# A change to a kernel

A Trainium2 kernel in Tile for eight cores. Each change is traced through the code before it is run; then its result is given, and at the end why.

## The inputs

From the reference program:

~~~python
kernel_name = 'mk_decoder_postln_d1_seqx_r2_c735e5'
~~~

The reference program's inputs, by name, type and shape, before any split over the cores:

~~~text
x: bfloat16 [16, 224, 512]
ctx_1024: bfloat16 [16, 750, 512]
L0_attn_Wq: bfloat16 [32, 32]
L0_attn_Wk: bfloat16 [32, 32]
L0_attn_Wv: bfloat16 [32, 32]
L0_attn_Wu: bfloat16 [512, 512]
L0_attn_bu: bfloat16 [512]
L0_xattn_Wq: bfloat16 [512, 512]
L0_xattn_bq: bfloat16 [512]
L0_xattn_Wk: bfloat16 [512, 512]
L0_xattn_bk: bfloat16 [512]
L0_xattn_Wv: bfloat16 [512, 512]
L0_xattn_bv: bfloat16 [512]
L0_ffn_wf: bfloat16 [512, 512]
L0_ffn_uf: bfloat16 [512, 512]
L0_ffn_bf: bfloat16 [512]
L0_ffn_wi: bfloat16 [512, 512]
L0_ffn_ui: bfloat16 [512, 512]
L0_ffn_bi: bfloat16 [512]
L0_ffn_wc: bfloat16 [512, 512]
L0_ffn_uc: bfloat16 [512, 512]
L0_ffn_bc: bfloat16 [512]
L0_ffn_wo: bfloat16 [512, 512]
L0_ffn_uo: bfloat16 [512, 512]
L0_ffn_bo: bfloat16 [512]
L0_ffn_in_c: bfloat16 [512]
~~~

## The kernel

This version passes the check below.

~~~python
from contextlib import ExitStack
import concourse.bass as bass
import concourse.tile as tile
from concourse import mybir
from concourse.kernels.custom_comms.mesh import tile_mesh_alltoall_device
from concourse.libnrt import PhysicalAddress, get_dma_mask_from_physical, logical_to_physical_core_id
F32 = mybir.dt.float32
BF = mybir.dt.bfloat16
AF = mybir.ActivationFunctionType
ALU = mybir.AluOpType
AX = mybir.AxisListType
GROUPS = [list(range(8))]
NEG = -1.0e30
D = 512
B = 224
HB = 112
T2 = 750
NB = 28
NENG = 8
def to_rank0(arm):
    dst = logical_to_physical_core_id(arm.logical - arm.logical % 8, arm.node_id_4)
    mask = get_dma_mask_from_physical(arm.pa.phys, dst)
    eng = [e for e in range(16) if mask >> e & 1][:NENG]
    assert len(eng) == NENG
    pa = PhysicalAddress.from_phys(dst)
    return pa.pnc, pa.rid, sum(1 << e for e in eng)
def input_shard_spec():
    return {}
def kernel(tc, ins, outs):
    nc = tc.nc
    out = outs[0]
    pid = nc.partition_id()
    pe, dve, act, pool = nc.tensor, nc.vector, nc.scalar, nc.gpsimd
    with (
        tc.sbuf_pool(name="consts", bufs=1) as cp,
        tc.sbuf_pool(name="work", bufs=2) as wp,
        tc.psum_pool(name="ps_s", bufs=2) as ps_s,
        tc.psum_pool(name="ps_m", bufs=2) as ps_m,
        tc.psum_pool(name="ps_z", bufs=1) as ps_z,
    ):
        early = ExitStack()
        ep = early.enter_context(tc.sbuf_pool(name="early", bufs=1))
        x = ins["x"]
        ctx = ins["ctx_1024"]
        dma = nc.sync
        def sb(shape, name, dt=BF, **kw):
            return cp.tile(shape, dt, name=name, **kw)
        xT = [sb([128, 4, 240], f"xT{p}") for p in range(2)]
        xn = [sb([128, 2, D], f"xn{p}") for p in range(2)]
        cT = [ep.tile([128, 4, 752], BF, name=f"cT{p}") for p in range(2)]
        cn = [ep.tile([128, 6, D], BF, name=f"cn{p}") for p in range(2)]
        def load_x(p):
            row = pid + 8 * p
            dma.dma_start_transpose(
                out=xT[p][:, :, 0:B], in_=x[bass.ds(row, 1), :, :].rearrange("o b d -> (o b) d")
            )
            dma.dma_start(
                out=xn[p][0:HB], in_=x[bass.ds(row, 1), :, :].rearrange("o (h p) d -> (o p) h d", p=HB)
            )
            for h in range(2):
                dma.dma_start(out=xn[p][HB:HB + 1, h, :], in_=ins["L0_attn_bu"][:].unsqueeze(0))
        def load_ctx_t(p):
            src = ctx[bass.ds(pid + 8 * p, 1), :, :].rearrange("o b d -> (o b) d")
            dma.dma_start_transpose(out=cT[p][:, :, 0:736], in_=src[0:736, :])
            dma.dma_start_transpose(out=cT[p][:, :, 736:752], in_=src[734:750, :])
        def load_ctx_n(p):
            src = ctx[bass.ds(pid + 8 * p, 1), :, :].rearrange("o b d -> (o b) d")
            dma.dma_start(out=cn[p][:, 0:5, :], in_=src[0:640, :].rearrange("(k p) d -> p k d", p=128))
            dma.dma_start(out=cn[p][0:110, 5, :], in_=src[640:750, :])
        slot = {"L0_attn_Wu": "sA", "L0_ffn_wo": "sA", "L0_xattn_Wq": "sB", "L0_ffn_uo": "sB"}
        def load_wT(name):
            t = sb([128, 4, D], "T_" + name, tag=slot.get(name, "T_" + name))
            dma.dma_start_transpose(out=t[:], in_=ins[name][:, :])
            return t
        def load_w(name):
            t = sb([128, 4, D], "N_" + name, tag=slot.get(name, "N_" + name))
            dma.dma_start(out=t[:], in_=ins[name][:, :].rearrange("(k p) d -> p k d", p=128))
            return t
        def load_col(name):
            t = sb([128, 4], "C_" + name)
            with nc.allow_non_contiguous_dma(reason="small bias"):
                dma.dma_start(out=t[:], in_=ins[name][:].rearrange("(k p) -> p k", p=128))
            return t
        w3 = sb([32, 3, 32], "w3")
        load_x(0)
        for i, n in enumerate(("L0_attn_Wq", "L0_attn_Wk", "L0_attn_Wv")):
            nc.scalar.dma_start(out=w3[:, i, :], in_=ins[n][:, :])
        wuT = load_wT("L0_attn_Wu")
        wq = load_w("L0_xattn_Wq")
        wk = load_w("L0_xattn_Wk")
        bq = load_col("L0_xattn_bq")
        load_x(1)
        gb = [load_col("L0_ffn_b" + g) for g in "ifc"]
        inc = load_col("L0_ffn_in_c")
        load_ctx_t(0)
        x1s = [[sb([128, D], f"x1_{p}{i}") for i in range(2)] for p in range(2)]
        for p in range(2):
            for i in range(2):
                dma.dma_start(out=x1s[p][i][HB:HB + 1, :], in_=ins["L0_xattn_bv"][:].unsqueeze(0))
        load_ctx_n(0)
        wvT = load_wT("L0_xattn_Wv")
        gW = [load_wT("L0_ffn_w" + g) for g in "ifc"]
        gU = [load_wT("L0_ffn_u" + g) for g in "ifc"]
        load_ctx_n(1)
        bo = sb([1, D], "bo")
        dma.dma_start(out=bo[:], in_=ins["L0_ffn_bo"][:].unsqueeze(0))
        load_ctx_t(1)
        onesr = sb([1, 128], "onesr")
        dve.memset(onesr[:], 1.0)
        warm = sb([1, 8], "warm")
        act.activation(warm[:], onesr[:, 0:8], AF.Exp)
        ident = sb([128, 128], "ident")
        pool.memset(ident[:], 0.0)
        pool.affine_select(out=ident[:], in_=ident[:], pattern=[[-1, 128]], base=0, channel_multiplier=1,
                           compare_op=ALU.not_equal, fill=1.0)
        id4 = sb([32, 4, 32], "id4")
        dve.memset(id4[:], 0.0)
        dve.tensor_copy(id4[:], ident[0:32, 0:32].unsqueeze(1).to_broadcast([32, 4, 32]))
        maskS = sb([HB, 4, HB], "maskS")
        dve.memset(maskS[:], 0.0)
        pool.affine_select(out=maskS[:], in_=maskS[:], pattern=[[0, 4], [-1, HB]], base=0, channel_multiplier=1,
                           compare_op=ALU.is_ge, fill=NEG)
        oh = sb([128, 4, 128], "oh")
        dve.memset(oh[:], 0.0)
        for r in range(4):
            pool.affine_select(out=oh[32 * r:32 * r + 32], in_=oh[32 * r:32 * r + 32], pattern=[[-1, 4], [0, 128]],
                               base=0, channel_multiplier=1, compare_op=ALU.not_equal, fill=1.0)
        identb = sb([128, 128], "identb")
        pool.memset(identb[:], 0.0)
        pool.affine_select(out=identb[:], in_=identb[:], pattern=[[-1, 128]], base=0, channel_multiplier=1,
                           compare_op=ALU.not_equal, fill=1.0)
        pool.affine_select(out=identb[:, 0:HB], in_=identb[:, 0:HB], pattern=[[0, HB]], base=-HB, channel_multiplier=1,
                           compare_op=ALU.not_equal, fill=1.0)
        mhalf = sb([128, 2], "mhalf", F32)
        dve.memset(mhalf[:], -0.5)
        xo, qT, yT, PT0, PT1, q2T, UT, nm = [], [], [], [], [], [], [], []
        for p in range(2):
            xo.append(ep.tile([HB, 2, 16, 33], BF, name=f"xo{p}"))
            dve.memset(xo[p][:, :, :, 32:33], 1.0)
            dve.memset(xT[p][:, :, B:240], 0.0)
            qT.append(sb([128, 4, 240], f"qT{p}"))
            dve.memset(qT[p][:, :, B:240], 0.0)
            PT0.append(ep.tile([HB, 2, 16, 128], BF, name=f"PT0{p}"))
            dve.memset(PT0[p][:, :, :, HB:128], 0.0)
            PT1.append(sb([HB, 16, 128], f"PT1{p}"))
            dve.memset(PT1[p][:, :, HB:128], 0.0)
            nm.append(sb([HB, 2, 4, 32], f"nm{p}"))
            dve.memset(nm[p][:], 0.0)
            for lst, nme in ((yT, "yT"), (q2T, "q2T"), (UT, "UT")):
                ts = []
                for i in range(2):
                    t = sb([128, 4, 128], f"{nme}{p}{i}")
                    dve.memset(t[:, :, HB:128], 0.0)
                    ts.append(t)
                lst.append(ts)
        zi = [0]
        zfree = [True]
        def misc(name, dt=F32, n=512, z=False):
            if z and zfree[0]:
                zi[0] ^= 1
                return ps_z.tile([128, n], dt, name=name, tag=f"Z{zi[0]}")
            return ps_m.tile([128, n], dt, name=name, tag="misc")
        def stile(name):
            return ps_s.tile([128, 2, 512], F32, name=name, tag="S")
        wqr = sb([32, 4, 32], "wqr")
        dve.tensor_copy(wqr[:], w3[:, 0, :].unsqueeze(1).to_broadcast([32, 4, 32]))
        aq = sb([128, 128], "aq")
        wv4 = sb([128, 128], "wv4")
        dve.memset(aq[:], 0.0)
        dve.memset(wv4[:], 0.0)
        pt = misc("pa")
        pe.matmul(pt[:, 0:32], lhsT=wqr[:].rearrange("p r c -> p (r c)"), rhs=w3[:, 1, :], start=True, stop=True)
        for r in range(4):
            q = slice(32 * r, 32 * r + 32)
            (dve.tensor_scalar if r % 2 else lambda o, i, s, _, __: act.activation(o, i, AF.Copy, scale=s))(
                aq[q, q], pt[q, 0:32], float(D) ** -0.5, None, ALU.mult)
        pt = misc("pv")
        pe.matmul(pt[:, 0:32], lhsT=id4[:].rearrange("p r c -> p (r c)"), rhs=w3[:, 2, :], start=True, stop=True)
        for r in range(4):
            q = slice(32 * r, 32 * r + 32)
            dve.tensor_copy(wv4[q, q], pt[q, 0:32])
        wvu = sb([128, 4, D], "wvu")
        def fold_self():
            for g in range(4):
                pt = misc("pvu", z=True)
                pe.matmul(pt[:], lhsT=wv4[:], rhs=wuT[:, g, :], start=True, stop=True)
                act.copy(wvu[:, g, :], pt[:])
                yield
        wa = sb([128, 4, D], "wa")
        bqk = sb([128, 4], "bqk", F32)
        def fold_xattn():
            for dc in range(4):
                pt = misc("pwa", z=True)
                for k in range(4):
                    pe.matmul(pt[:], lhsT=wq[:, k, dc * 128:dc * 128 + 128], rhs=wk[:, k, :], start=(k == 0), stop=(k == 3))
                act.copy(wa[:, dc, :], pt[:])
                yield
            pt = misc("pbq", z=True)
            for dc in range(4):
                for k in range(4):
                    pe.matmul(pt[:, dc:dc + 1], lhsT=wk[:, k, dc * 128:dc * 128 + 128], rhs=bq[:, k:k + 1],
                              start=(k == 0), stop=(k == 3))
            dve.tensor_copy(bqk[:], pt[:, 0:4])
        gbs = sb([128, 3, 4], "gbs", F32)
        GS = (2.0, 2.0, 4.0)
        def prep_gates():
            for q in range(3):
                tc.keep_in_program_order(pool.tensor_scalar(gbs[:, q, :], gb[q][:], GS[q], None, ALU.mult))
            tc.keep_in_program_order(dve.tensor_scalar(gU[2][:], gU[2][:], 2.0, None, ALU.mult))
        last_pow = {}
        def layernorm(dst, src, tag):
            st = wp.tile([HB, 6], F32, name="st_" + tag)
            mv = wp.tile([HB, 2], F32, name="mv_" + tag)
            rs = wp.tile([HB, 1], F32, name="rs_" + tag)
            dve.bn_stats(st[:], src)
            dve.bn_aggr(mv[:], st[:])
            dve.tensor_scalar(rs[:], mv[:, 1:2], 1e-5, None, ALU.add)
            last_pow[tag] = pool.tensor_tensor(rs[:], rs[:], mhalf[0:HB, 0:1], ALU.pow)
            if tag == "a":
                dve.tensor_scalar(dst, src, mv[:, 0:1], rs[:], ALU.subtract, ALU.mult)
            else:
                nb = wp.tile([HB, 1], F32, name="nb_" + tag)
                dve.scalar_tensor_tensor(nb[:], mv[:, 0:1], -1.0, rs[:], ALU.mult, ALU.mult)
                act.activation(dst, src, AF.Identity, bias=nb[:], scale=rs[:])
        snd = [sb([128, 8, 4, NB], f"snd{p}", tag=f"snd{p}") for p in range(2)]
        rcv = [sb([128, 8, 4, NB], f"rcv{p}") for p in range(2)]
        def self_attention(p, z, side=iter(())):
            pool.tensor_copy(xo[p][:, :, :, 0:32], xn[p][0:HB].rearrange("p i (h c) -> p i h c", c=32))
            for gg in range(2):
                pt = misc("pq", z=z)
                for g2 in range(2):
                    pe.matmul(pt[:, g2 * B:(g2 + 1) * B], lhsT=aq[:], rhs=xT[p][:, gg * 2 + g2, 0:B], start=True, stop=True)
                act.copy(qT[p][:, gg * 2:gg * 2 + 2, 0:B], pt[:, 0:2 * B].rearrange("p (g b) -> p g b", g=2))
                yield
            nmp = wp.tile([HB, 2, 4, 4], F32, name="nmp")
            nmT = wp.tile([128, 2, HB], BF, name="nmT")
            def row_max(ib, jb, u):
                S = stile("S")
                diag = ib == jb
                if diag:
                    for r2 in range(2):
                        pe.matmul(S[:, r2, 0:448], lhsT=ident[0:HB, :], rhs=maskS[:].rearrange("p g j -> p (g j)"),
                                  start=True, stop=False, skip_group_check=True)
                for g in range(4):
                    for r2 in range(2):
                        q = slice(32 * (2 * u + r2), 32 * (2 * u + r2) + 32)
                        pe.matmul(S[:, r2, g * HB:(g + 1) * HB],
                                  lhsT=qT[p][q, g, ib * HB:ib * HB + 128],
                                  rhs=xT[p][q, g, jb * HB:(jb + 1) * HB],
                                  start=(not diag and g == 0), stop=True, skip_group_check=True)
                sv = S[0:HB, :, 0:448].rearrange("p r (g j) -> p r g j", g=4)
                dst = nm[p][:, 0, 2 * u:2 * u + 2, 0:4] if ib == 0 else nmp[:, jb, 2 * u:2 * u + 2, :]
                dve.tensor_reduce(dst, sv, axis=AX.X, op=ALU.max, negate=True)
            def max_T(ib):
                if ib:
                    dve.tensor_tensor(nm[p][:, 1, :, 0:4], nmp[:, 0], nmp[:, 1], ALU.min)
                ptb = misc("pnm", BF, 1024, z=z)
                pe.transpose(ptb[:, 0:HB], nm[p][:, ib].rearrange("p r g -> p (r g)"), ident[0:HB, 0:HB])
                dve.tensor_copy(nmT[:, ib, :], ptb[:, 0:HB])
            def exps(ib, jb, u):
                S = stile("S2")
                for g in range(4):
                    for r2 in range(2):
                        q = slice(32 * (2 * u + r2), 32 * (2 * u + r2) + 32)
                        pe.matmul(S[:, r2, g * HB:(g + 1) * HB],
                                  lhsT=xT[p][q, g, jb * HB:jb * HB + 128],
                                  rhs=qT[p][q, g, ib * HB:(ib + 1) * HB],
                                  start=(g == 0), stop=False, skip_group_check=True)
                    for r2 in range(2):
                        q = slice(32 * (2 * u + r2), 32 * (2 * u + r2) + 32)
                        pe.matmul(S[:, r2, g * HB:(g + 1) * HB], lhsT=oh[q, g, :], rhs=nmT[q, ib, :],
                                  start=False, stop=True, skip_group_check=True)
                sv = S[0:HB, :, 0:448].rearrange("p r (g j) -> p r g j", g=4)
                if jb == 0:
                    dst = PT0[p][:, ib, 8 * u:8 * u + 8, 0:HB]
                else:
                    dst = PT1[p][:, 8 * u:8 * u + 8, 0:HB]
                act.activation(dst.rearrange("p (r g) i -> p r g i", r=2), sv, AF.Exp)
                if ib == jb:
                    pool.affine_select(out=dst, in_=dst, pattern=[[0, 8], [1, HB]], base=0, channel_multiplier=-1,
                                       compare_op=ALU.is_ge, fill=0.0)
            def values(ib):
                Y = stile("Y")
                for r in range(4):
                    for g in range(4):
                        h, q = 4 * g + r, 4 * r + g
                        o = Y[:, h // 8, (h % 8) * 33:(h % 8) * 33 + 33]
                        first = r == 0 and g in (0, 2)
                        pe.matmul(o, lhsT=PT0[p][:, ib, q, :], rhs=xo[p][:, 0, h, :],
                                  start=first, stop=(ib == 0), skip_group_check=True)
                        if ib:
                            pe.matmul(o, lhsT=PT1[p][:, q, :], rhs=xo[p][:, 1, h, :],
                                      start=False, stop=True, skip_group_check=True)
                yv = Y[0:HB, :, 0:264].rearrange("p t (h c) -> p t h c", c=33)
                rec = wp.tile([HB, 2, 8], F32, name="rec")
                dve.reciprocal(rec[:], yv[:, :, :, 32])
                yn = wp.tile([HB, 2, 8, 32], BF, name="yn")
                dve.tensor_tensor(yn[:], yv[:, :, :, 0:32], rec[:].unsqueeze(3).to_broadcast([HB, 2, 8, 32]), ALU.mult)
                ptb = misc("pyt", BF, 1024, z=z)
                ynf = yn[:].rearrange("p t h c -> p (t h c)")
                for g in range(4):
                    pe.transpose(ptb[:, g * HB:(g + 1) * HB], ynf[:, g * 128:(g + 1) * 128], ident[0:HB, 0:HB])
                act.copy(yT[p][ib][:, :, 0:HB], ptb[:, 0:4 * HB].rearrange("p (g b) -> p g b", g=4))
            row_max(0, 0, 0)
            yield
            row_max(0, 0, 1)
            yield
            row_max(1, 1, 0)
            max_T(0)
            yield
            row_max(1, 1, 1)
            yield
            exps(0, 0, 0)
            yield
            row_max(1, 0, 0)
            yield
            exps(0, 0, 1)
            yield
            row_max(1, 0, 1)
            yield
            max_T(1)
            values(0)
            yield
            for jb in (1, 0):
                for u in range(2):
                    exps(1, jb, u)
                    yield
                    next(side, None)
                    yield
            values(1)
            yield
        def out_proj(p, ib, z):
            pt = misc("po", z=z)
            pe.matmul(pt[:], lhsT=identb[0:HB + 1, :], rhs=xn[p][0:HB + 1, ib, :], start=True, stop=False)
            for g in range(4):
                pe.matmul(pt[:], lhsT=yT[p][ib][:, g, :], rhs=wvu[:, g, :], start=False, stop=(g == 3))
            layernorm(x1s[p][ib][0:HB, :], pt[0:HB, :], "a")
        def cross_attention(p, ib, z=False):
            x1 = x1s[p][ib]
            x1T = wp.tile([128, 4, HB], BF, name="x1T")
            ptb = misc("pxt", BF, 1024, z=z)
            for k in range(4):
                pe.transpose(ptb[:, k * HB:(k + 1) * HB], x1[0:HB, k * 128:(k + 1) * 128], ident[0:HB, 0:HB])
            act.copy(x1T[:], ptb[:, 0:4 * HB].rearrange("p (k b) -> p k b", k=4))
            yield
            pt = misc("pq2", z=z)
            for dc in range(4):
                for k in range(4):
                    pe.matmul(pt[:, dc * HB:(dc + 1) * HB], lhsT=wa[:, k, dc * 128:(dc + 1) * 128], rhs=x1T[:, k, :],
                              start=(k == 0), stop=(k == 3))
            qt = q2T[p][ib]
            dve.tensor_tensor(qt[:, :, 0:HB], pt[:, 0:4 * HB].rearrange("p (k b) -> p k b", k=4),
                              bqk[:].unsqueeze(2).to_broadcast([128, 4, HB]), ALU.add)
            yield
            S = stile("Sx")
            for k in range(4):
                pe.matmul(S[:, 0, :], lhsT=qt[:, k, :], rhs=cT[p][:, k, 0:512], start=(k == 0), stop=(k == 3), skip_group_check=True)
                pe.matmul(S[:, 1, 0:224], lhsT=qt[:, k, :], rhs=cT[p][:, k, 512:736], start=(k == 0), stop=(k == 3), skip_group_check=True)
                pe.matmul(S[:, 1, 224:238], lhsT=qt[:, k, :], rhs=cT[p][:, k, 738:752], start=False, stop=(k == 3), skip_group_check=True)
            sv = S[0:HB].rearrange("p t j -> p (t j)")[:, 0:T2]
            nmx = wp.tile([HB, 1], F32, name="nmx")
            dve.tensor_reduce(nmx[:], sv, axis=AX.X, op=ALU.max, negate=True)
            P = wp.tile([HB, 768], BF, name="P")
            sm = wp.tile([HB, 1], F32, name="sm")
            act.activation(P[:, 0:T2], sv, AF.Exp, bias=nmx[:], accum_out=sm[:])
            rr = wp.tile([HB, 1], F32, name="rr")
            dve.reciprocal(rr[:], sm[:])
            dve.tensor_scalar(P[:, 0:T2], P[:, 0:T2], rr[:], None, ALU.mult)
            yield
            ptb = misc("pR", BF, 1024, z=z)
            for c in range(6):
                w = 128 if c < 5 else 110
                pe.transpose(ptb[0:w, c * HB:(c + 1) * HB], P[:, c * 128:c * 128 + w], ident[0:HB, 0:HB])
            PT2 = wp.tile([128, 6, HB], BF, name="PT2")
            dve.tensor_copy(PT2[:, 0:3, :], ptb[:, 0:3 * HB].rearrange("p (k b) -> p k b", k=3))
            act.copy(PT2[:, 3:5, :], ptb[:, 3 * HB:5 * HB].rearrange("p (k b) -> p k b", k=2))
            dve.tensor_copy(PT2[0:110, 5, :], ptb[0:110, 5 * HB:6 * HB])
            yield
            pt = misc("pu", z=z)
            for dc in range(4):
                for c in range(6):
                    w = 128 if c < 5 else 110
                    pe.matmul(pt[:, dc * HB:(dc + 1) * HB], lhsT=cn[p][0:w, c, dc * 128:(dc + 1) * 128], rhs=PT2[0:w, c, :],
                              start=(c == 0), stop=(c == 5))
            act.copy(UT[p][ib][:, :, 0:HB], pt[:, 0:4 * HB].rearrange("p (g b) -> p g b", g=4))
            yield
            pt = misc("pxo", z=z)
            pe.matmul(pt[:], lhsT=identb[0:HB + 1, :], rhs=x1[0:HB + 1, :], start=True, stop=False)
            for k in range(4):
                pe.matmul(pt[:], lhsT=UT[p][ib][:, k, :], rhs=wvT[:, k, :], start=False, stop=(k == 3))
            x2 = wp.tile([HB, D], BF, name="x2")
            layernorm(x2[:], pt[0:HB, :], "b")
            yield
            ptb = misc("px2", BF, 1024, z=z)
            for k in range(4):
                pe.transpose(ptb[:, k * HB:(k + 1) * HB], x2[:, k * 128:(k + 1) * 128], ident[0:HB, 0:HB])
            act.copy(snd[p][:, 4 * ib:4 * ib + 4].rearrange("p s k b -> p k s b"),
                     ptb[:, 0:4 * HB].rearrange("p (k s b) -> p k s b", k=4, s=4))
            yield
        def exchange(p):
            tc.hold_ready_signals(GROUPS, last_pow["b"].ins)
            tile_mesh_alltoall_device(
                tc,
                rcv[p][:].rearrange("p r k b -> p r (k b)"),
                snd[p][:].rearrange("p r k b -> p r (k b)"),
                replica_groups=GROUPS,
            )
        XP = [sb([128, 2, 6, 8, NB], f"XP{p}") for p in range(2)]
        def gate_inputs(p, t0, t1):
            n = (t1 - t0) * NB
            ts = slice(t0, t1)
            for hf in range(2):
                for q in range(3):
                    pt = misc("pg")
                    for o2 in range(2):
                        oc = 2 * hf + o2
                        for k in range(4):
                            pe.matmul(pt[:, o2 * n:(o2 + 1) * n], lhsT=gW[q][:, k, oc * 128:(oc + 1) * 128],
                                      rhs=rcv[p][:, ts, k, :], start=(k == 0), stop=(k == 3))
                    if q == 1:
                        for o2 in range(2):
                            act.activation(XP[p][:, hf, q * 2 + o2, ts, :].rearrange("p t b -> p (t b)"), pt[:, o2 * n:(o2 + 1) * n],
                                           AF.Identity, bias=gbs[:, q, 2 * hf + o2:2 * hf + o2 + 1], scale=GS[q])
                    else:
                        dve.scalar_tensor_tensor(
                            XP[p][:, hf, q * 2:q * 2 + 2, ts, :].rearrange("p o t b -> p o (t b)"),
                            pt[:, 0:2 * n].rearrange("p (o n) -> p o n", o=2), GS[q],
                            gbs[:, q, 2 * hf:2 * hf + 2].unsqueeze(2).to_broadcast([128, 2, n]), ALU.mult, ALU.add)
                    yield
        state = {}
        def scan_init():
            for hf in range(2):
                G = wp.tile([128, 4, 2, NB], F32, name=f"G{hf}")
                sbf = wp.tile([128, 2, NB], BF, name=f"sb{hf}")
                src = inc[:, 2 * hf:2 * hf + 2].unsqueeze(2).to_broadcast([128, 2, NB])
                tc.keep_in_program_order(dve.tensor_scalar(G[:, 3], src, 2.0, None, ALU.mult))
                tc.keep_in_program_order(dve.tensor_scalar(sbf[:], src, 2.0, None, ALU.mult))
                state[hf] = (G, sbf)
        def scan(p):
            for t in range(8):
                Z = [ps_z.tile([128, 512], F32, name=f"Zs{hf}", tag=f"Z{hf}")[:, 0:6 * NB].rearrange("p (q b) -> p q b", b=NB)
                     for hf in range(2)]
                for hf in range(2):
                    pe.matmul(Z[hf], lhsT=ident[:], rhs=XP[p][:, hf, :, t, :], start=True, stop=False, skip_group_check=True)
                def mm(hf, ks, qs=range(3)):
                    for q in qs:
                        for o2 in range(2):
                            oc = 2 * hf + o2
                            for k in ks:
                                pe.matmul(Z[hf][:, q * 2 + o2, :], lhsT=gU[q][:, k, oc * 128:(oc + 1) * 128],
                                          rhs=state[k // 2][1][:, k % 2, :], start=False, stop=(k == 3), skip_group_check=True)
                mm(0, (0, 1))
                mm(1, (0, 1), (0,))
                mm(0, (2, 3))
                mm(1, (0, 1), (1, 2))
                mm(1, (2, 3))
                for hf in range(2):
                    G = state[hf][0]
                    act.activation(G[:, 0:3], Z[hf].rearrange("p (q o) b -> p q o b", q=3), AF.Tanh, scale=0.25)
                    ab = wp.tile([128, 2, 2, NB], F32, name=f"ab{hf}")
                    dve.scalar_tensor_tensor(ab[:].rearrange("p q o b -> p (q o b)"), G[:, 0:2].rearrange("p q o b -> p (q o b)"), 1.0,
                                             G[:, 2:4].rearrange("p q o b -> p (q o b)"), ALU.add, ALU.mult)
                    Gn = wp.tile([128, 4, 2, NB], F32, name=f"G{hf}")
                    sbf = wp.tile([128, 2, NB], BF, name=f"sb{hf}")
                    dve.scalar_tensor_tensor(sbf[:], ab[:, 1], 0.5, ab[:, 0], ALU.mult, ALU.add)
                    if p == 0 or t < 7:
                        dve.scalar_tensor_tensor(Gn[:, 3], ab[:, 1], 0.5, ab[:, 0], ALU.mult, ALU.add)
                    state[hf] = (Gn, sbf)
                yield
        rp = {}
        def repack(p):
            rp[p] = sb([128, 4, 8, NB], f"rp{p}")
            pool.tensor_copy(rp[p][:], rcv[p][:].rearrange("p t k b -> p k t b"))
        H = []
        def rows(rt, k):
            return rp[rt // 2][:, k, (rt % 2) * 4:(rt % 2) * 4 + 4, :].rearrange("p t b -> p (t b)")
        def out_pre(p):
            repack(p)
            H.append(stile("H"))
            yield
            for rt in (2 * p, 2 * p + 1):
                hv = H[p][:, rt % 2, 0:448].rearrange("p (t o b) -> p t o b", t=4, o=4)
                for oc in range(4):
                    for k in range(4):
                        pe.matmul(hv[:, :, oc, :], lhsT=woT[:, k, oc * 128:(oc + 1) * 128], rhs=rows(rt, k),
                                  start=(oc == 0 and k == 0), stop=(k == 3), skip_group_check=True)
                    yield
        Y = {}
        def residual(rt):
            yp = misc("yp") if rt < 2 else ps_z.tile([128, 512], F32, name="yp", tag=f"Z{3 - rt}")
            Y[rt] = yp
            for k in range(4):
                pe.matmul(yp[0:HB, k * 128:(k + 1) * 128], lhsT=rows(rt, k), rhs=ident[:],
                          start=(k == 0), stop=False, skip_group_check=True)
        def seq(*gens):
            for g in gens:
                yield from g
        def call(f, *a):
            f(*a)
            yield
        def run(*pairs, until=None):
            live = [[g, n] for g, n in pairs]
            while live:
                if until:
                    for _ in range(until[1]):
                        next(until[0], None)
                for e in list(live):
                    for _ in range(e[1]):
                        if next(e[0], live) is live:
                            live.remove(e)
                            break
        head = self_attention(0, False)
        for _ in range(4):
            next(head)
        run((head, 1), (seq(fold_self(), fold_xattn()), 1))
        woT = load_wT("L0_ffn_wo")
        uoT = load_wT("L0_ffn_uo")
        side = seq(call(out_proj, 1, 0, True), cross_attention(1, 0, True))
        filler = self_attention(1, True, side)
        run(
            (seq(call(out_proj, 0, 0, False), cross_attention(0, 0)), 1),
            (seq(call(out_proj, 0, 1, False), cross_attention(0, 1)), 1),
            until=(filler, 2),
        )
        exchange(0)
        zfree[0] = False
        prep_gates()
        scan_init()
        for _ in gate_inputs(0, 0, 2):
            pass
        def second():
            yield from filler
            a = side
            b = seq(call(out_proj, 1, 1, False), cross_attention(1, 1))
            for _ in a:
                yield
                if next(b, a) is a:
                    break
                yield
            yield from b
            exchange(1)
            tc.keep_in_program_order(dve.tensor_scalar(uoT[:], uoT[:], 0.5, None, ALU.mult))
            yield
            yield from out_pre(0)
            yield from gate_inputs(1, 0, 2)
        run((scan(0), 1), (seq(gate_inputs(0, 2, 4), gate_inputs(0, 4, 8)), 3), (second(), 3))
        run((scan(1), 1), (seq(gate_inputs(1, 2, 4), gate_inputs(1, 4, 8)), 3), (out_pre(1), 1))
        early.close()
        with tc.sbuf_pool(name="outp", bufs=1) as op:
            every = op.tile([HB, 4, 8, D], BF, name="every")
            cu = ps_z.tile([128, 512], F32, name="cu", tag="Z0")[:, 0:4 * NB].rearrange("p (o b) -> p o b", o=4)
            for oc in range(4):
                pe.matmul(cu[:, oc, :], lhsT=bo[:, oc * 128:(oc + 1) * 128], rhs=onesr[:, 0:NB],
                          start=(oc == 0), stop=False, skip_group_check=True)
            for k in range(4):
                for oc in range(4):
                    pe.matmul(cu[:, oc, :], lhsT=uoT[:, k, oc * 128:(oc + 1) * 128], rhs=state[k // 2][1][:, k % 2, :],
                              start=False, stop=(k == 3), skip_group_check=True)
            cs = sb([128, 4, NB], "cs", F32)
            dve.tensor_copy(cs[:], cu)
            with tc.collective(replica_groups=GROUPS, shared_outs=[every[:]], sems=4) as cc:
                for rt in range(4):
                    if rt == 0:
                        for r in range(4):
                            residual(r)
                    nh = 2 if rt == 0 else 1
                    no = 4 // nh
                    hv = H[rt // 2][:, rt % 2, 0:448].rearrange("p (t n) -> p t n", t=4)
                    hs = wp.tile([128, 4, 4, NB], F32, name="hs")
                    hh = wp.tile([128, 4, 4, NB], BF, name="hh")
                    st = wp.tile([HB, nh, 6], F32, name=f"st_c{nh}")
                    for i in range(nh):
                        o = slice(i * no, (i + 1) * no)
                        n = slice(i * no * NB, (i + 1) * no * NB)
                        dve.tensor_tensor(hs[:, :, o, :].rearrange("p t o b -> p t (o b)"), hv[:, :, n],
                                          cs[:, o, :].rearrange("p o b -> p (o b)").unsqueeze(1).to_broadcast([128, 4, no * NB]),
                                          ALU.add)
                        act.activation(hh[:, o].rearrange("p o t b -> p t o b"), hs[:, :, o, :], AF.Tanh)
                        for oc in range(o.start, o.stop):
                            pe.matmul(Y[rt][0:HB, oc * 128:(oc + 1) * 128], lhsT=hh[:, oc].rearrange("p t b -> p (t b)"),
                                      rhs=ident[:], start=False, stop=True, skip_group_check=True)
                        dve.bn_stats(st[:, i, :], Y[rt][0:HB, i * no * 128:(i + 1) * no * 128])
                    mv = wp.tile([HB, 2], F32, name="mv_c")
                    rs = wp.tile([HB, 1], F32, name="rs_c")
                    nb = wp.tile([HB, 1], F32, name="nb_c")
                    dve.bn_aggr(mv[:], st[:].rearrange("p h s -> p (h s)"))
                    pool.tensor_scalar(rs[:], mv[:, 1:2], 1e-5, None, ALU.add)
                    pool.tensor_tensor(rs[:], rs[:], mhalf[0:HB, 0:1], ALU.pow)
                    fin = wp.tile([HB, D], BF, name=f"fin{rt}")
                    dve.scalar_tensor_tensor(nb[:], mv[:, 0:1], -1.0, rs[:], ALU.mult, ALU.mult)
                    act.activation(fin[:], Y[rt][0:HB, :], AF.Identity, bias=nb[:], scale=rs[:])
                    for arm in tc.SwitchCoreId([mybir.EngineType.Pool, mybir.EngineType.SP]):
                        rank = arm.logical % 8
                        to, rid, mask = to_rank0(arm)
                        cc.remote_dma(every[:, rt, rank], fin[:], remote_sem=cc.sems[rt], pid=to, routing_id=rid,
                                      dma_engine_mask=mask)
                        if rank == 0:
                            cc.wait_inc(cc.sems[rt], 8 * NENG, acquire=[every[:, rt]])
                            for t4 in range(4):
                                dma.dma_start(
                                    out=out[rt * 4 + t4, :, :].rearrange("(r b) d -> b r d", b=NB),
                                    in_=every[t4 * NB:(t4 + 1) * NB, rt],
                                )
~~~

## The check

Each version is built for the chip and then run in the instruction-level simulator with its race detector on. The run must end, and the outputs must be finite and agree with the reference within bounds. A version can fail by a data race, a semaphore race, a deadlock, NaN or inf, wrong values, a read of memory that it has not written, or a refusal by the build. The simulator fills memory that was never written with NaN and refuses most reads of bytes that still belong to an earlier tile. Tile gives a tile its slot at its first write; tiles of one tag take their slots in the order in which the code first writes them, while other ready work may be reordered; a deadlock over slots is found when the kernel is built. The race detector takes semaphore waits and drains, with what follows from them, as order. Queue order serves between TensorE's matmuls and transposes, except in the row-tile case below; on another engine it does not order a compute instruction's write after an earlier compute instruction's read, whatever the distance. It also counts as data races, when nothing orders them, two engines on one PSUM bank and 32-partition quadrant, reads included; two matmuls from different row tiles of one tiling mode into one bank and quadrant; and two Pool instructions in which different Q7 cores both read or both write the same 16 partitions, the cores being counted from each operand's start partition. A wait on an engine's compute instruction covers its earlier compute instructions. Most reads of SBUF or PSUM bytes last written under another tensor's name are refused, padding included.

## Change 1, to the kernel above

~~~diff
--- before.py
+++ after.py
@@ -214,7 +214,7 @@
             rs = wp.tile([HB, 1], F32, name="rs_" + tag)
             dve.bn_stats(st[:], src)
             dve.bn_aggr(mv[:], st[:])
-            dve.tensor_scalar(rs[:], mv[:, 1:2], 1e-5, None, ALU.add)
+            pool.tensor_scalar(rs[:], mv[:, 1:2], 1e-5, None, ALU.add)
             last_pow[tag] = pool.tensor_tensor(rs[:], rs[:], mhalf[0:HB, 0:1], ALU.pow)
             if tag == "a":
                 dve.tensor_scalar(dst, src, mv[:, 0:1], rs[:], ALU.subtract, ALU.mult)
@@ -487,11 +487,16 @@
                     yield
         Y = {}
         def residual(rt):
-            yp = misc("yp") if rt < 2 else ps_z.tile([128, 512], F32, name="yp", tag=f"Z{3 - rt}")
-            Y[rt] = yp
+            if rt == 0:
+                Y[rt] = [misc("yp")[0:HB, 0:256], misc("yp")[0:HB, 0:256]]
+            elif rt < 3:
+                Y[rt] = [ps_z.tile([128, 512], F32, name="yp", tag=f"Z{2 - rt}")[0:HB, :]]
+            else:
+                Y[rt] = [misc("yp")[0:HB, :]]
+            n = 4 // len(Y[rt])
             for k in range(4):
-                pe.matmul(yp[0:HB, k * 128:(k + 1) * 128], lhsT=rows(rt, k), rhs=ident[:],
-                          start=(k == 0), stop=False, skip_group_check=True)
+                pe.matmul(Y[rt][k // n][:, k % n * 128:(k % n + 1) * 128], lhsT=rows(rt, k), rhs=ident[:],
+                          start=(k % n == 0), stop=False, skip_group_check=True)
         def seq(*gens):
             for g in gens:
                 yield from g
@@ -530,6 +535,8 @@
             pass
         def second():
             yield from filler
+            tc.keep_in_program_order(dve.tensor_scalar(uoT[:], uoT[:], 0.5, None, ALU.mult))
+            yield
             a = side
             b = seq(call(out_proj, 1, 1, False), cross_attention(1, 1))
             for _ in a:
@@ -539,7 +546,6 @@
                 yield
             yield from b
             exchange(1)
-            tc.keep_in_program_order(dve.tensor_scalar(uoT[:], uoT[:], 0.5, None, ALU.mult))
             yield
             yield from out_pre(0)
             yield from gate_inputs(1, 0, 2)
@@ -561,7 +567,7 @@
             with tc.collective(replica_groups=GROUPS, shared_outs=[every[:]], sems=4) as cc:
                 for rt in range(4):
                     if rt == 0:
-                        for r in range(4):
+                        for r in range(3):
                             residual(r)
                     nh = 2 if rt == 0 else 1
                     no = 4 // nh
@@ -577,9 +583,9 @@
                                           ALU.add)
                         act.activation(hh[:, o].rearrange("p o t b -> p t o b"), hs[:, :, o, :], AF.Tanh)
                         for oc in range(o.start, o.stop):
-                            pe.matmul(Y[rt][0:HB, oc * 128:(oc + 1) * 128], lhsT=hh[:, oc].rearrange("p t b -> p (t b)"),
+                            pe.matmul(Y[rt][i][:, (oc - o.start) * 128:(oc - o.start + 1) * 128], lhsT=hh[:, oc].rearrange("p t b -> p (t b)"),
                                       rhs=ident[:], start=False, stop=True, skip_group_check=True)
-                        dve.bn_stats(st[:, i, :], Y[rt][0:HB, i * no * 128:(i + 1) * no * 128])
+                        dve.bn_stats(st[:, i, :], Y[rt][i])
                     mv = wp.tile([HB, 2], F32, name="mv_c")
                     rs = wp.tile([HB, 1], F32, name="rs_c")
                     nb = wp.tile([HB, 1], F32, name="nb_c")
@@ -588,16 +594,23 @@
                     pool.tensor_tensor(rs[:], rs[:], mhalf[0:HB, 0:1], ALU.pow)
                     fin = wp.tile([HB, D], BF, name=f"fin{rt}")
                     dve.scalar_tensor_tensor(nb[:], mv[:, 0:1], -1.0, rs[:], ALU.mult, ALU.mult)
-                    act.activation(fin[:], Y[rt][0:HB, :], AF.Identity, bias=nb[:], scale=rs[:])
+                    act.activation(fin[:, 0:D // nh], Y[rt][0], AF.Identity, bias=nb[:], scale=rs[:])
+                    if nh == 2:
+                        dve.tensor_scalar(fin[:, D // 2:D], Y[rt][1], mv[:, 0:1], rs[:], ALU.subtract, ALU.mult)
+                        residual(3)
                     for arm in tc.SwitchCoreId([mybir.EngineType.Pool, mybir.EngineType.SP]):
                         rank = arm.logical % 8
-                        to, rid, mask = to_rank0(arm)
-                        cc.remote_dma(every[:, rt, rank], fin[:], remote_sem=cc.sems[rt], pid=to, routing_id=rid,
-                                      dma_engine_mask=mask)
-                        if rank == 0:
-                            cc.wait_inc(cc.sems[rt], 8 * NENG, acquire=[every[:, rt]])
-                            for t4 in range(4):
-                                dma.dma_start(
-                                    out=out[rt * 4 + t4, :, :].rearrange("(r b) d -> b r d", b=NB),
-                                    in_=every[t4 * NB:(t4 + 1) * NB, rt],
-                                )
+                        if rank:
+                            to, rid, mask = to_rank0(arm)
+                            cc.remote_dma(every[:, rt, rank], fin[:], remote_sem=cc.sems[rt], pid=to, routing_id=rid,
+                                          dma_engine_mask=mask)
+                            continue
+                        if rt == 0:
+                            cc.wait_entry_barrier(synchronizes=[every[:]])
+                        dma.dma_start(out=out[rt * 4:rt * 4 + 4, 0:NB, :], in_=fin[:].rearrange("(t b) d -> t b d", t=4))
+                        cc.wait_inc(cc.sems[rt], 7 * NENG, acquire=[every[:, rt]])
+                        for t4 in range(4):
+                            dma.dma_start(
+                                out=out[rt * 4 + t4, NB:, :].rearrange("(r b) d -> b r d", b=NB),
+                                in_=every[t4 * NB:(t4 + 1) * NB, rt, 1:8],
+                            )
~~~

### Trace

1. The diff in order.
 - `layernorm`: the add of 1e-5 into `rs` moves from DVE to Pool (SBUF only).
 - `residual`: `Y[rt]` becomes a list. rt 0 takes two `misc` tiles, rt 1 takes Z1, rt 2 takes Z0, rt 3 takes `misc`; `start` follows `k % n`.
 - `second`: the halving of `uoT` moves ahead of the `side` loop, with a yield.
 - Tail loop: three residuals are issued up front, and `residual(3)` after `fin` of rt 0.
 - The hh matmuls and `bn_stats` index `Y[rt][i]`.
 - `fin` of rt 0 is written half by ACT and half by DVE.
 - `SwitchCoreId`: only nonzero ranks send. Rank 0 waits on the entry barrier once, stores `fin` directly, waits for 7 * NENG, and stores ranks 1 to 7.

2. `pool.tensor_scalar(rs[:], mv[:, 1:2], 1e-5, None, ALU.add)` reads `mv`, [112,2] F32 in SBUF, after `bn_aggr`. The next Pool instruction reads `rs` in place. Can a Q7 core see another core's partitions? Both operands start at partition 0, so core k serves 16k to 16k+15 in both instructions. The Trainium skill's GPSIMD page limits its warning to partitions that a different core wrote. Tile orders the DVE to Pool edge by its tracked dependency. `last_pow` is still the pow, and PSUM is not touched.

3. PSUM space: S has 2 x 2 banks, misc 2, Z0 and Z1 one each, so 8. For rt 0, n = 2: k=0 starts tile 0 at columns 0:128, k=1 adds columns 128:256 with start false, k=2 starts tile 1, k=3 fills its 128:256. Does k=2's clear harm tile 0? The two are separate misc tiles and so separate banks. k=1 finds bits cleared by k=0 and overwrites. For rt 1, n = 4: k=0 starts the bank and k=1..3 overwrite cleared columns. The middle and last tiles behave alike.

4. Do the slots cycle? Both misc slots were last held by `pg` tiles, whose ACT or DVE reads are already issued, so rt 0 takes both. Z1 held the last `Zs1`, read by its tanh before. Z0 held `cu`, and `dve.tensor_copy(cs[:], cu)` precedes `residual(2)` without needing it. `residual(3)` asks for misc again after `bn_stats`, the ACT read of `Y[0][0]` and the DVE read of `Y[0][1]` have been written in the code. None of those waits for rt 3. No slot cycle arises. H[0] and H[1] keep the S slots, and no later `stile` is requested.

5. The hh matmuls for rt 0, i=0 use oc 0 and 1 at local columns 0 and 128; for i=1, oc 2 and 3 use (2-2)*128 = 0 and 128. For rt 3, i=0, oc=3 gives 384:512. `bn_stats` of i=0 reads one bank while PE may write the other. Two statistics of 256 elements each feed `bn_aggr`, as before. ACT reads `Y[0][0]` while DVE reads `Y[0][1]`: different banks, so no collision. `fin[:, 0:256]` and `fin[:, 256:512]` cover all 512 columns, and (y - mean) * rs equals the ACT form. The DVE operation has one PSUM tensor and two F32 pointer scalars, which is legal.

6. The `uoT` halving: the weights load by DMA into slot sB once the fold matmuls have released `L0_xattn_Wq`. Those matmuls all precede `second()`. The only reader is the `cu` matmul group much later. One extra yield shifts the interleaving; are any misc tiles held across yields? In `cross_attention` and `gate_inputs` each misc tile is filled and drained between two yields, so the shift moves no slot into a cycle. The scaling still happens exactly once.

7. Semaphores: seven senders each use NENG = 8 engines, so `cc.sems[rt]` reaches 56, and `7 * NENG` is 56. rt 0, a middle rt and rt 3 have separate semaphores. Rank 0 issues no remote DMA, so its own barrier wait is written explicitly under `if rt == 0`. The internals of `wait_entry_barrier` are not printed. `every[:, rt, 0]` is never written now; is it read? The load is `every[t4 * NB:(t4 + 1) * NB, rt, 1:8]`, so it is not.

8. Shapes of the gathered store: `out[rt*4+t4, 28:, :]` has 196 rows = 7 x 28, rearranged to [28,7,512]. The source is [28,7,512], with partitions 28*t4 onward as dim 0. Values and rows agree. Across the two stores, rows 0:28 and 28:224 of each of four batches are disjoint.

9. The direct store of rank 0: `out=out[rt * 4:rt * 4 + 4, 0:NB, :], in_=fin[:].rearrange("(t b) d -> t b d", t=4)`. The destination has steps 224*512, 512 and 1, so its t and b do not merge. The SBUF source is a 3-D view: t steps 28 partitions, count 4; b steps one partition, count 28; d steps 1, count 512. Which dimension carries partitions? Two do, t and b.

10. The Trainium skill's DMA page warns of exactly an SBUF-side pattern whose non-leading dim steps whole partitions: the DGE takes the partition from dim 0 only and applies later steps inside that partition's row. Traced for rt 0: t = 0, 1, 2, 3 select partitions 0, 28, 56, 84. b = 0 reads the proper 1024-byte row. b = 1 should read partition 1, but steps one row of `fin` onward in partition 0, past the end of `fin`'s 512 elements. b = 27 lies about 27 KiB beyond its start.

11. Is there an escape? In the source alone, t and b run in ascending partition order, but the code asks for [4,28,512]. The page's exemption concerns a destination walked by a shape register; this is a source. The older form, `every[t4 * NB:(t4 + 1) * NB, rt]`, put one partition dimension first in each of four DMAs. On the page's reading, the bytes past `fin` belong to other work tiles or to tiles not yet written, such as a later `fin`. The check refuses such bytes or finds them unwritten. Whether a lowering step splits the DMA into legal parts is not printed.

12. Weighing: PSUM slots, the semaphore count and the moved scaling all close. The one new access that does not close is rank 0's `fin` view in step 9, met on every schedule at rt 0. The forecast is that this read leaves `fin` and lands on bytes that are unwritten or another tile's. The main doubt is that the builder may lower the ascending split per partition, in which case the version would pass.

Verdict before the run: it reads memory that it has not written, or goes out of bounds (chance of passing: 45 in 100).

### Result

The version read memory that it had not written, or went out of bounds.

~~~text
concourse.bass_interp.WorkerFailure: Worker process crashed during simulation: 1 (exit code 1)
Worker 1 raised ValueError: fin0_2965: access pattern [[14336, 4], [1, 14336]] at element offset 0, with 2-byte elements, spans bytes [0, 28672) of each partition, counted from the tensor's first byte there, but the tensor's bytes there are [0, 1024). On trn2 a run past the end does not wrap into the next partition: it lands on whatever is allocated after the tensor in the same one. Keep the access inside the tensor, or allocate one tensor that covers the whole range
~~~

## Trying a fix

Steps 9 and 10 found it. In rank 0's direct store of `fin0`, 14336 is 28 x 512 elements: four starts 28 partitions apart, then `b` and `d` merged into one run of 28672 bytes against the 1024 of a row. Each `t` gets its own DMA.

~~~diff
--- before.py
+++ after.py
@@ -608,5 +608,6 @@
                         if rt == 0:
                             cc.wait_entry_barrier(synchronizes=[every[:]])
-                        dma.dma_start(out=out[rt * 4:rt * 4 + 4, 0:NB, :], in_=fin[:].rearrange("(t b) d -> t b d", t=4))
+                        for t4 in range(4):
+                            dma.dma_start(out=out[rt * 4 + t4, 0:NB, :], in_=fin[t4 * NB:(t4 + 1) * NB, :])
                         cc.wait_inc(cc.sems[rt], 7 * NENG, acquire=[every[:, rt]])
                         for t4 in range(4):
~~~

Each of the four stores reads 28 partitions by 512 elements, with partitions in dim 0 alone and no run past 1024 bytes. Rows 0 to 27 of each batch are still written once. The patch adds three DMAs per `rt` and no tile or semaphore count. What remains open is what the first fault may have hidden: the explicit entry barrier, the count of 56 and the late `residual(3)`. They close on reading, so a pass is likely. Chance of passing: 82 in 100.

The patched version passed the check.

The run confirms that the four stores, each with 28 partitions in dim 0, keep the read inside `fin`; the patched version was not run on a chip. The patch cures the fault and writes no wait. It gives up only the single store per `rt`: there are now four. The run also passed with the entry barrier, the count of 56 and the late `residual(3)`, but tested none of them alone.

## Why change 1 failed

The rule that decides the case is on the Trainium skill's DMA page: on the SBUF side the partition comes from dim 0 alone, and later steps run inside that partition's row. Before the change rank 0 sent the whole of `fin` by `cc.remote_dma`, and stored from `every` by four DMAs with one partition dim each. A chip would be harmed: wrong bytes would reach `out` without an error.

The trace in hindsight. Steps 9 and 10 decided it, and their numbers recount: b = 27 starts 27 * 1024 = 27648 bytes, 27 KiB, past the start, and its row ends at 28672.

Step 6 holds: `uoT` shares slot sB with `L0_xattn_Wq`, whose fold matmuls all precede `second()`.

The doubt in steps 11 and 12, that lowering might split the DMA into legal parts, is settled: the view kept t outermost and was refused, for its range and before any question of unwritten bytes. Step 7 left the internals of `wait_entry_barrier` open; the patched version keeps that call and passes. Step 1 has rank 0 wait for 7 * NENG, which is inexact: `cc.wait_inc` only declares that count and holds no engine, and rank 0's later accesses of `every[:, rt]`, here the four stores that read it, wait for it.

To carry over. In any DMA with an SBUF side, and above all where the partition axis of a tile is split, check that only dim 0 of the SBUF view steps partitions, and multiply the later steps out against the tile's row bytes. A destination walked through a shape register is exempt from the first of these.
